# A change to a kernel

A Trainium2 kernel in raw Bass. Each change is traced through the code before it is run; then its result is given, and at the end why.

## The inputs

From the reference program:

~~~python
kernel_name = 'mk_audio_tower_d1_tok_audfeat512_r4_c9ef6a'
~~~

The reference program's inputs, by name, type and shape:

~~~text
x: float32 [32, 375, 128]
L0_tok_weight: float32 [128, 384]
L0_tok_bias: float32 [128]
L0_attn_W_qk: float32 [128, 128]
L0_attn_W_v: float32 [128, 128]
L0_attn_b_v: float32 [128]
L0_ffn_gate_weight: float32 [128, 16]
L0_ffn_w1: float32 [16, 128, 128]
L0_ffn_b1: float32 [16, 128]
L0_ffn_w2: float32 [16, 128, 128]
L0_ffn_b2: float32 [16, 128]
~~~

## The kernel

This version passes the check below. Parts that the changes do not touch are left out, as marked.

~~~python
from contextlib import ExitStack
import concourse.bass as bass
from concourse import mybir
F32 = mybir.dt.float32
BF16 = mybir.dt.bfloat16
I32 = mybir.dt.int32
U32 = mybir.dt.uint32
ALU = mybir.AluOpType
ACT = mybir.ActivationFunctionType
AX_X = mybir.AxisListType.X
P = 128
NEG = -3.0e38
class Step:
    def __init__(self, j, x, a, c, r, r_in_group, r_group, t, tables, f, f_group, expert, next_expert, next_group,
                 prepares):
        self.j, self.x, self.a, self.c, self.r, self.f = j, x, a, c, r, f
        self.t, self.tables = t, tables
        self.r_in_group, self.r_group, self.f_group = r_in_group, r_group, f_group
        self.expert, self.next_expert, self.next_group, self.prepares = expert, next_expert, next_group, prepares
def first(i):
    return isinstance(i, int) and i == 0
def audio_tower_block(nc, x, w_tok, b_tok, w_qk, w_v, b_v, w_gate, w1, b1, w2, b2, out, xn2_rows, slots_dram):
    B, NTOK, D = x.shape
    CTX = w_tok.shape[1] // D
    S = NTOK - CTX + 1
    E = w_gate.shape[1]
    CAP = S // E * 2
    TILES = -(-S // P)
    SP = TILES * P
    LAST = S - (TILES - 1) * P
    LASTX = NTOK - (TILES - 1) * P
    G = P // E
    GROUPS = B // G
    SLOTS = G * CAP
    ROUNDS = -(-CAP // 8)
    LAST_SLOTS = SLOTS - 2 * P
    PAIRS = E // 2
    NF = GROUPS * PAIRS
    SCALE = float(D) ** -0.5
    EPS = 1e-5
    SLOPE = 0.5
    GELU_C = 0.044715
    GELU_S = 0.7978845608028654
    RSQRT_MAGIC = 1597463007.0 + 0.5 * (2.0 ** 31 - 2.0 ** 23)
    assert TILES == 3 and D == P and G * E == P and SLOTS <= 3 * P and G == PAIRS
    XCOLS = (TILES - 1) * P + P + CTX - 1
    ROWS = [P, P, LAST_SLOTS]
    SW = [P * (t + 1) for t in range(TILES)]
    SO = [0, P, 3 * P]
    out_rows = out.rearrange("b s d -> (b s) d")
    x_rows = x.rearrange("b s d -> (b s) d")
    with ExitStack() as ctx:
        def sb(name, shape, dt=F32):
            return ctx.enter_context(nc.sbuf_tensor(name, shape, dt))
        def sem(name):
            return ctx.enter_context(nc.semaphore(name))
        ident = sb("ident", [P, P])
        dist_bias = sb("dist_bias", [P, TILES, SP])
# ... lines 59 to 65 left out
        w_gate_sb = sb("w_gate_sb", [P, E])
# ... lines 67 to 76 left out
        hres = sb("hres", [P, TILES, D])
# ... lines 78 to 80 left out
        probs = sb("probs", [P, 6 * P])
        row_max = sb("row_max", [P, TILES])
        neg_max = sb("neg_max", [P, TILES])
        row_sum = sb("row_sum", [P, TILES])
        row_inv = sb("row_inv", [P, TILES])
        probsT = sb("probsT", [P, 6, P])
        h2 = sb("h2", [P, TILES, D])
        xn2 = sb("xn2", [P, TILES, D])
# ... lines 89 to 93 left out
        xn2T = sb("xn2T", [P, SP])
        r_max = sb("r_max", [P, TILES, 1])
        r_exp = sb("r_exp", [P, TILES, E])
        r_sum = sb("r_sum", [P, TILES, 1])
        aff = sb("aff", [P, TILES, E, G])
        affT = sb("affT", [P, S])
        top_val = sb("top_val", [P, 8 * ROUNDS])
        top_idx = sb("top_idx", [P, 8 * ROUNDS], U32)
# ... lines 102 to 119 left out
        ps = [ctx.enter_context(nc.psum_tensor(f"bank{i}", [P, 512], F32)) for i in range(8)]
        ps_x = ps[1]
        ps_q = ps[0]
        ps_v = ps[2]
        ps_s = [ps[3], ps[4]]
# ... lines 125 to 136 left out
        x_vec = sem("x_vec")
        x_stats = sem("x_stats")
        h_kept = sem("h_kept")
        v_copied = sem("v_copied")
        a_vec = sem("a_vec")
        c_vec = sem("c_vec")
        rsqrt_vec = sem("rsqrt_vec")
# ... lines 144 to 154 left out
        s_done = sem("s_done")
        max_ready = sem("max_ready")
        exp_done = sem("exp_done")
        pT_done = sem("pT_done")
        pT_copied = sem("pT_copied")
        pv_done = sem("pv_done")
        attn_added = sem("attn_added")
        xn2_ready = sem("xn2_ready")
        rows_stored = sem("rows_stored")
        xn2_transposed = sem("xn2_transposed")
        xn2T_copied = sem("xn2T_copied")
        logits_done = sem("logits_done")
        logits_read = sem("logits_read")
        r_exp_done = sem("r_exp_done")
        r_vec = sem("r_vec")
        aff_ready = sem("aff_ready")
        aff_transposed = sem("aff_transposed")
        t_vec = sem("t_vec")
# ... lines 173 to 223 left out
        def split_bias(eng, cols, done, ready):
            raw, rows = bias_raw[:, cols], bias_rows[:, cols]
            p1, p2 = (bias_parts[:, k, cols] for k in range(2))
            eng.tensor_copy(p1, raw).then_inc(done, 1)
            eng.wait_ge(done, 1)
            eng.tensor_copy(rows[0:1, :], p1[0:1, :]).then_inc(done, 1)
            eng.wait_ge(done, 2)
            eng.tensor_tensor(raw, raw, p1, ALU.subtract).then_inc(done, 1)
            eng.wait_ge(done, 3)
            eng.tensor_copy(p2, raw).then_inc(done, 1)
            eng.wait_ge(done, 4)
            eng.tensor_copy(rows[32:33, :], p2[32:33, :]).then_inc(done, 1)
            eng.wait_ge(done, 5)
            eng.tensor_tensor(raw, raw, p2, ALU.subtract).then_inc(done, 1)
            eng.wait_ge(done, 6)
            eng.tensor_copy(rows[64:65, :], raw[64:65, :]).then_inc(ready, 1)
        def alone(eng):
            eng.sem_inc(spacer[0 if eng is nc.gpsimd else 1], 1)
        @block.sync
        def _(sp):
            def load_x(b):
                r = b * NTOK
                sp.dma_start(xs[:, 0:2, :], x_rows[bass.ds(r, 2 * P), :].rearrange("(t p) d -> p t d", p=P)) \
                    .then_inc(x_loaded, 16)
                sp.dma_start(xs[0:LASTX, 2, :], x_rows[bass.ds(r + 2 * P, LASTX), :]).then_inc(x_loaded, 16)
            def store_rows(b, in_group, g):
                for dst, r, src in ((out_rows, b * S, h2), (xn2_rows[g], in_group * S, xn2)):
                    sp.dma_start(dst[bass.ds(r, 2 * P), :].rearrange("(t p) d -> p t d", p=P), src[:, 0:2, :]) \
                        .then_inc(rows_stored, 16)
                    sp.dma_start(dst[bass.ds(r + 2 * P, LAST), :], src[0:LAST, 2, :]).then_inc(rows_stored, 16)
            def step(at):
                def load(weights, buf, loaded, half, used):
                    if at.f is not None:
                        sp.wait_ge(used, at.f * 2 + half + 1)
                    sp.dma_start(buf[half][:, :], weights[bass.ds(at.next_expert + half, 1)]
                                 .rearrange("a d n -> (a d) n")).then_inc(loaded[half], 16)
                if at.r is not None:
                    sp.wait_ge(xn2_ready, at.r + 1)
                    if not first(at.r):
                        sp.wait_ge(rows_stored, at.r * 64)
# ... lines 264 to 279 left out
            for dst, src in ((w_tok_raw[:, :], w_tok), (w_v_raw[:, :], w_v), (b1_raw[:, :], b1),
                             (w_qk_sb[:, :], w_qk), (w_gate_sb[:, :], w_gate)):
                sp.dma_start(dst, src).then_inc(consts_loaded, 16)
            sp.wait_ge(vec_setup, 2)
            for part in range(3):
                row = bias_raw[32 * part:32 * part + 1, :]
                for col, src in ((0, b_tok.rearrange("(a d) -> a d", a=1)), (D, b_v.rearrange("(a d) -> a d", a=1)),
                                 (2 * D, b2.rearrange("(a e) d -> a (e d)", a=1))):
                    sp.dma_start(row[:, col:col + src.shape[1]], src).then_inc(bias_loaded, 16)
            steps(sp, step)
            sp.wait_ge(scattered[1], NF * 48)
        @block.gpsimd
        def _(pool):
            pool.memset(ident[:, :], 0.0).then_inc(pool_setup, 1)
            pool.iota(slot_base_i[:, :], pattern=[[0, 1]], base=0, channel_multiplier=1).then_inc(pool_setup, 1)
            pool.wait_ge(pool_setup, 2)
            pool.affine_select(out=ident[:, :], in_=ident[:, :], compare_op=ALU.not_equal, fill=1.0, base=0,
                               pattern=[[-1, P]], channel_multiplier=1).then_inc(pool_setup, 1)
            pool.iota(dist_bias[:, :, :], pattern=[[-P, TILES], [1, SP]], base=0, channel_multiplier=-1,
                      allow_small_or_imprecise_dtypes=True).then_inc(pool_setup, 1)
            pool.wait_ge(pool_setup, 4)
            pool.tensor_scalar(dist_bias[:, :, :], dist_bias[:, :, :], SLOPE, None, ALU.mult).then_inc(pool_setup, 1)
            pool.wait_ge(pool_setup, 5)
            pool.affine_select(out=dist_bias[:, :, :], in_=dist_bias[:, :, :], compare_op=ALU.is_ge, fill=NEG, base=0,
                               pattern=[[P, TILES], [-1, SP]], channel_multiplier=1).then_inc(pool_setup, 1)
            pool.wait_ge(pool_setup, 6)
            pool.wait_ge(bias_loaded, 16 * 9)
            split_bias(pool, slice(2 * D, (2 + E) * D), pool_split, b2_ready)
            pool.wait_ge(b2_ready, 1)
            def gather(f, half, g):
                pool.wait_ge(gather_idx_ready[half], f + 1)
                if not first(f):
                    pool.wait_ge(xg_transposed, f * 2 - 1 + half)
                alone(pool)
                for tt in range(TILES):
                    n = ROWS[tt]
                    pool.indirect_dma_start(
                        out=xg[half][0:n, tt, :], out_offset=None, in_=xn2_rows[g],
                        in_offset=bass.IndirectOffsetOnAxis(ap=gather_idx[0:n, half, tt:tt + 1], axis=0)) \
                        .then_inc(gathered[half], 16)
# ... lines 320 to 334 left out
            def step(at):
                if at.tables is not None:
                    pool.wait_ge(rows_stored, 64 * G * (at.tables + 1))
                if at.prepares:
                    for half in range(2):
                        gather(0 if at.f is None else at.f + 1, half, at.next_group)
                if at.f is not None:
                    for half in range(2):
                        scatter(at.f, half)
# ... lines 344 to 347 left out
        def _(pe):
# ... lines 349 to 354 left out
            tr(ps[6][:, 0:P], w_v_raw[:, :], ident[:, :])
            tr(ps[6][:, P:P + E], b1_raw[:, :], ident[0:E, 0:E]).then_inc(weights_transposed, 1)
            pe.wait_ge(weights_ready, 1)
            def bias(out_ap, col, start):
                return mm(out_ap, ones_bf[:, 0:out_ap.shape[0]], bias_rows[:, col], start=start, stop=False)
            def step(at):
                x, a, c, r, t, f = at.x, at.a, at.c, at.r, at.t, at.f
                def gather_transpose(half):
                    pe.wait_ge(gathered[half], f * 48 + 48)
                    if not first(f):
                        pe.wait_ge(u_copied, f * 2 + half - 1)
                    for tt in range(TILES):
                        n = ROWS[tt]
                        last = tr(ps_f[half][:, tt * P:tt * P + n], xg[half][0:n, tt, :], ident[0:n, 0:n])
                    last.then_inc(xg_transposed, 1)
                def ffn1(half):
                    pe.wait_ge(xgT_copied, f * 2 + half + 1)
                    pe.wait_ge(w1_loaded[half], f * 16 + 16)
                    mm(ps_f[half][:, 0:SLOTS], w1_sb[half][:, :], xgT[half][:, :], start=True, stop=True).then_inc(ffn1_done, 1)
                def ffn2(half):
                    pe.wait_ge(hid_ready, f * 2 + half + 1)
                    pe.wait_ge(w2_loaded[half], f * 16 + 16)
                    if not (first(f) and half == 0):
                        pe.wait_ge(y_ready, f * 2 + half)
                    for tt in range(TILES):
                        n = ROWS[tt]
                        tile = ps_y[0:n, tt * P:(tt + 1) * P]
                        bias(tile, bass.ds((at.expert + half + 2) * D, D), True)
                        last = mm(tile, hidT[half][:, tt * P:tt * P + n], w2_sb[half][:, :], start=False, stop=True)
                    last.then_inc(ffn2_done, 1)
# ... lines 385 to 394 left out
                    last.then_inc(xn_transposed, 1)
                if c is not None:
                    pe.wait_ge(exp_done, c * 3 + 3)
                    if at.tables is not None:
                        pe.wait_ge(t_vec, 18 * at.tables + 1)
                    for tt in range(TILES):
                        bank, off = (ps_s[0], SO[tt]) if tt < 2 else (ps_s[1], 0)
                        for k in range(tt + 1):
                            last = tr(bank[:, off + k * P:off + (k + 1) * P],
                                      probs[:, SO[tt] + k * P:SO[tt] + (k + 1) * P], ident[:, :])
                        if tt > 0:
                            last.then_inc(pT_done, 1)
                if x is not None:
                    pe.wait_ge(x_loaded, x * 32 + 32)
                    if not first(x):
                        pe.wait_ge(relu_done, x)
# ... lines 411 to 413 left out
                    last.then_inc(x_transposed, 1)
                if f is not None:
                    ffn1(0)
                if a is not None:
                    pe.wait_ge(xnT_copied, a + 1)
                    mm(ps_q[:, 0:SP], w_qk_sb[:, :], xnT[:, :], start=True, stop=True).then_inc(q_done, 1)
                if f is not None:
                    ffn1(1)
                if c is not None:
                    pe.wait_ge(v_copied, c + 1)
                    pe.wait_ge(pT_copied, c * 2 + 2)
                    for tt in range(TILES):
                        for k in range(tt + 1):
# ... lines 427 to 429 left out
                if at.tables is not None:
                    pe.wait_ge(slots_loaded, 16 * (at.tables + 1))
                    if f is not None and not first(f):
                        pe.wait_ge(y_ready, f * 2)
# ... lines 434 to 449 left out
                if f is not None:
                    if at.tables is not None:
                        pe.wait_ge(tab_ready, at.tables + 1)
                    if first(f):
                        pe.wait_ge(b2_ready, 1)
                    ffn2(0)
                if a is not None:
                    pe.wait_ge(q_copied, a + 1)
                    if c is not None:
                        pe.wait_ge(pT_copied, c * 2 + 2)
                    for tt in range(TILES):
                        bank, off = (ps_s[0], SO[tt]) if tt < 2 else (ps_s[1], 0)
                        last = mm(bank[:, off:off + SW[tt]], qT[:, tt * P:(tt + 1) * P], xnT[:, 0:SW[tt]],
                                  start=True, stop=True)
                        if tt > 0:
                            last.then_inc(s_done, 1)
                if f is not None:
                    ffn2(1)
                if r is not None:
                    pe.wait_ge(xn2_ready, r + 1)
                    if c is not None:
                        pe.wait_ge(attn_added, c + 1)
                    for tt in range(TILES):
                        last = tr(ps_v[:, tt * P:(tt + 1) * P], xn2[:, tt, :], ident[:, :])
                    last.then_inc(xn2_transposed, 1)
                if r is not None:
                    pe.wait_ge(xn2T_copied, r + 1)
                    for tt in range(TILES):
                        last = mm(ps_v[:, SP + tt * E:SP + (tt + 1) * E], xn2T[:, tt * P:(tt + 1) * P],
                                  w_gate_sb[:, :], start=True, stop=True)
                    last.then_inc(logits_done, 1)
                if t is not None:
                    pe.wait_ge(aff_ready, G * (t + 1))
                    if a is not None:
                        pe.wait_ge(max_ready, a + 1)
                    for tt in range(TILES):
                        n = P if tt < TILES - 1 else LAST
                        last = tr(ps_s[1][:, tt * P:tt * P + n], aff[0:n, tt, :, :].rearrange("p e g -> p (e g)"),
                                  ident[0:n, 0:n])
                    last.then_inc(aff_transposed, 1)
                if a is not None:
                    if r is not None:
                        pe.wait_ge(logits_read, r + 1)
                    elif c is not None:
                        pe.wait_ge(attn_added, c + 1)
                    for tt in range(TILES):
                        tile = ps_v[:, tt * P:(tt + 1) * P]
# ... lines 497 to 501 left out
        def _(act):
            A = nc.scalar.activation
            act.wait_ge(weights_transposed, 1)
            A(w_tokT[:, :], ps[5][:, 0:CTX * D], ACT.Copy)
            A(w_vT[:, :], ps[6][:, 0:P], ACT.Copy)
            A(b1T[:, :], ps[6][:, P:P + E], ACT.Copy).then_inc(weights_ready, 1)
            def step(at):
                x, a, c, r, f = at.x, at.a, at.c, at.r, at.f
                def copy_gathered(half):
                    act.wait_ge(xg_transposed, f * 2 + half + 1)
                    A(xgT[half][:, :], ps_f[half][:, 0:SLOTS], ACT.Copy, scale=0.5).then_inc(xgT_copied, 1)
                def bias(half):
                    act.wait_ge(ffn1_done, f * 2 + half + 1)
                    act.wait_ge(pair_ready, f + 1)
                    if not first(f):
                        act.wait_ge(hid_ready, f * 2 + half - 1)
                    A(u[half][:, :], ps_f[half][:, 0:SLOTS], ACT.Identity, bias=half_b1[:, half:half + 1]) \
                        .then_inc(u_copied, 1)
                def square(half):
                    act.wait_ge(u_copied, f * 2 + half + 1)
                    A(u_sq[half][:, :], u[half][:, :], ACT.Square, scale=2.0 * GELU_C ** 0.5).then_inc(u_squared, 1)
                def tanh(half):
                    act.wait_ge(gelu_in_ready, f * 2 + half + 1)
                    A(tanh_out[half][:, :], gelu_in[half][:, :], ACT.Tanh, scale=2.0 * GELU_S).then_inc(tanh_done, 1)
                def weigh(half):
                    act.wait_ge(ffn2_done, f * 2 + half + 1)
                    act.wait_ge(table_ready, f + 1)
                    if not first(f):
                        act.wait_ge(scattered[half], f * 48)
                    for tt in range(TILES):
                        n = ROWS[tt]
                        last = A(y[half][0:n, tt, :], ps_y[0:n, tt * P:(tt + 1) * P], ACT.Copy,
                                 scale=gate[0:n, tt, half:half + 1])
                    last.then_inc(y_ready, 1)
# ... lines 536 to 539 left out
                if a is not None:
                    act.wait_ge(xn_transposed, a + 1)
                    A(xnT[:, :], ps_q[:, 0:SP], ACT.Copy).then_inc(xnT_copied, 1)
                if c is not None:
                    for i in range(2):
                        act.wait_ge(pT_done, c * 2 + i + 1)
                        A(probsT[:, 3 * i:3 * i + 3, :].rearrange("p a b -> p (a b)"), ps_s[i][:, 0:SP],
                          ACT.Copy).then_inc(pT_copied, 1)
                if f is not None:
                    bias(0)
                if f is not None:
                    square(0)
                if x is not None:
                    act.wait_ge(x_transposed, x + 1)
                    A(xT[:, 0:NTOK], ps_x[:, 0:NTOK], ACT.Copy).then_inc(xT_copied, 1)
                if f is not None:
                    bias(1)
                if f is not None:
                    square(1)
                if a is not None:
                    act.wait_ge(q_done, a + 1)
                    A(qT[:, :], ps_q[:, 0:SP], ACT.Copy, scale=SCALE).then_inc(q_copied, 1)
                if f is not None:
                    tanh(0)
                if f is not None:
                    tanh(1)
                if x is not None:
                    act.wait_ge(conv_done, x + 1)
                    if a is not None:
                        act.wait_ge(h_kept, a + 1)
                    A(h[:, :, :].rearrange("p a b -> p (a b)"), ps_x[:, 0:SP], ACT.Relu).then_inc(relu_done, 1)
                if f is not None:
                    weigh(0)
                if a is not None:
                    act.wait_ge(max_ready, a + 1)
                    for tt in range(TILES):
                        tile = probs[:, SO[tt]:SO[tt] + SW[tt]]
                        A(tile, tile, ACT.Exp, bias=neg_max[:, tt:tt + 1],
                          accum_out=row_sum[:, tt:tt + 1]).then_inc(exp_done, 1)
                if f is not None:
                    weigh(1)
                if r is not None:
                    act.wait_ge(xn2_transposed, r + 1)
                    A(xn2T[:, :], ps_v[:, 0:SP], ACT.Copy).then_inc(xn2T_copied, 1)
                if r is not None:
                    act.wait_ge(logits_read, r + 1)
                    A(r_exp[:, :, :], r_exp[:, :, :], ACT.Exp).then_inc(r_exp_done, 1)
                if a is not None:
                    act.wait_ge(v_done, a + 1)
                    A(v[:, :, :].rearrange("p a b -> p (a b)"), ps_v[:, 0:SP], ACT.Copy).then_inc(v_copied, 1)
            steps(act, step)
        @block.vector
        def _(dve):
            V = nc.vector
# ... lines 594 to 601 left out
            dve.wait_ge(vec_setup, 7)
            V.tensor_scalar(slot_base[:, :], slot_base_i[:, :], float(S), None, ALU.mult).then_inc(vec_setup, 1)
            dve.wait_ge(vec_setup, 8)
            dve.wait_ge(bias_loaded, 16 * 9)
            split_bias(V, slice(0, 2 * D), vec_split, bias_ready)
            dve.wait_ge(weights_ready, 1)
            def chain(sem_, base):
                count = [0]
                def add(ins):
                    count[0] += 1
                    ins.then_inc(sem_, 1)
                def link(ins, single=False):
                    add(ins)
                    dve.wait_ge(sem_, base + count[0])
                    if single:
                        alone(dve)
                return link, add
            def row_stats(link, src, side):
                for tt in range(TILES):
                    last = V.bn_stats(stats[:, side, tt, :], src[:, tt, :])
                link(last, single=True)
                for tt in range(TILES):
                    last = V.bn_aggr(mv[:, side * TILES + tt, :], stats[:, side, tt, :])
                return last
            def step(at):
                x, a, c, r, t, f = at.x, at.a, at.c, at.r, at.t, at.f
                def next_indices(half):
                    if f is not None:
                        dve.wait_ge(gathered[half], f * 48 + 48)
                        alone(dve)
                    V.tensor_copy(gather_idx[:, half, :], tab_idx[:, :, bass.ds(at.next_expert + half, 1)]
                                  .rearrange("p a e -> p (a e)")).then_inc(gather_idx_ready[half], 1)
                def make_tables(g):
                    if f is not None:
                        dve.wait_ge(table_ready, f + 1)
                    dve.wait_ge(tab_transposed, g + 1)
                    tab = ps_y[:, 0:TILES * 2 * E].rearrange("p (a w e) -> p a w e", a=TILES, w=2)
                    V.tensor_copy(tab_idx[:, :, :], tab[:, :, 0, :])
                    V.tensor_copy(tab_gate[:, :, :], tab[:, :, 1, :]).then_inc(tab_ready, 1)
                    dve.wait_ge(tab_ready, g + 1)
                def scatter_table():
                    if not first(f):
                        dve.wait_ge(scattered[1], f * 48)
                        dve.wait_ge(y_ready, f * 2)
                        alone(dve)
                    V.tensor_copy(gate[:, :, :], tab_gate[:, :, bass.ds(at.expert, 2)])
                    V.tensor_scalar(scatter_idx[:, :, :], tab_idx[:, :, bass.ds(at.expert, 2)],
                                    float(at.f_group * G * S), None, ALU.add).then_inc(table_ready, 1)
                def gelu_argument(half):
                    dve.wait_ge(u_squared, f * 2 + half + 1)
                    V.scalar_tensor_tensor(gelu_in[half][:, :], u_sq[half][:, :], 1.0, u[half][:, :], ALU.add, ALU.mult) \
                        .then_inc(gelu_in_ready, 1)
                def hidden(half):
                    dve.wait_ge(tanh_done, f * 2 + half + 1)
                    if not first(f):
                        dve.wait_ge(ffn2_done, f * 2 + half - 1)
                    V.scalar_tensor_tensor(hidT[half][:, :], tanh_out[half][:, :], 1.0, u[half][:, :], ALU.add, ALU.mult) \
                        .then_inc(hid_ready, 1)
                def rsqrt(i):
                    if i:
                        dve.wait_ge(rsqrt_vec, at.j * 9 + i)
                    if i == 0:
                        ins = V.tensor_scalar(nv[:, :], mv[:, :, 1], EPS, -0.5, ALU.add, ALU.mult)
                    elif i == 1:
                        ins = V.tensor_scalar(rstd[:, :].bitcast(U32), nv[:, :].bitcast(U32), -0.5, RSQRT_MAGIC,
                                              ALU.mult, ALU.add)
                    elif i in (2, 6):
                        ins = V.tensor_tensor(sq[:, :], rstd[:, :], rstd[:, :], ALU.mult)
                    elif i in (3, 7):
                        ins = V.scalar_tensor_tensor(sq[:, :], sq[:, :], 1.0 if i == 3 else 3.375, nv[:, :],
                                                     ALU.mult, ALU.mult)
                    elif i == 4:
                        ins = V.scalar_tensor_tensor(sq[:, :], sq[:, :], 5.0 / 3.0, sq[:, :], ALU.add, ALU.mult)
                    else:
                        ins = V.scalar_tensor_tensor(rstd[:, :], sq[:, :], 1.25 if i == 5 else 2.25, rstd[:, :],
                                                     ALU.add, ALU.mult)
                    ins.then_inc(rsqrt_vec, 1)
                def normalise(src, dst, side):
                    for tt in range(TILES):
                        k = side * TILES + tt
                        last = V.tensor_scalar(dst[:, tt, :], src[:, tt, :], mv[:, k, 0:1], rstd[:, k:k + 1],
                                               ALU.subtract, ALU.mult)
                    return last
                norms = x is not None or c is not None
                clink, cadd = chain(c_vec, None if c is None else c * 3)
                rlink, radd = chain(r_vec, None if r is None else r * 3)
                alink, aadd = chain(a_vec, a)
                xlink, xadd = chain(x_vec, x)
                if f is not None:
                    V.tensor_scalar(half_b1[:, :], b1T[:, bass.ds(at.expert, 2)], 0.5, None, ALU.mult) \
                        .then_inc(pair_ready, 1)
                if f is not None:
                    gelu_argument(0)
                if c is not None:
                    dve.wait_ge(exp_done, c * 3 + 3)
                    clink(V.reciprocal(row_inv[:, :], row_sum[:, :]))
                    dve.wait_ge(pv_done, c + 1)
                    if not first(c):
                        dve.wait_ge(rows_stored, c * 64)
                    for tt in range(TILES):
                        last = V.scalar_tensor_tensor(h2[:, tt, :], ps_v[:, tt * P:(tt + 1) * P],
                                                      row_inv[:, tt:tt + 1], hres[:, tt, :], ALU.mult, ALU.add)
                    last.then_inc(attn_added, 1)
                    dve.wait_ge(attn_added, c + 1)
                    alone(dve)
                if a is not None:
                    V.tensor_copy(hres[:, :, :], h[:, :, :]).then_inc(h_kept, 1)
                if c is not None:
                    cadd(row_stats(clink, h2, 1))
                if f is not None:
                    scatter_table()
                if at.tables is not None:
                    make_tables(at.tables)
                if at.prepares:
                    next_indices(0)
                    next_indices(1)
                if f is not None:
                    hidden(0)
                if f is not None:
                    gelu_argument(1)
                if f is not None:
                    hidden(1)
                if x is not None:
                    dve.wait_ge(relu_done, x + 1)
                    alone(dve)
                    row_stats(xlink, h, 0).then_inc(x_stats, 1)
                if a is not None:
                    for tt in range(TILES):
                        bank, off = (ps_s[0], SO[tt]) if tt < 2 else (ps_s[1], 0)
                        dve.wait_ge(s_done, a * 2 + 1 + (tt == 2))
                        alone(dve)
                        last = V.tensor_tensor_reduce(
                            out=probs[:, SO[tt]:SO[tt] + SW[tt]], in0=bank[:, off:off + SW[tt]],
                            in1=dist_bias[:, tt, 0:SW[tt]], scale=1.0, scalar=NEG, op0=ALU.add, op1=ALU.max,
                            accum_out=row_max[:, tt:tt + 1])
                    alink(last)
                    V.tensor_scalar(neg_max[:, :], row_max[:, :], -1.0, None, ALU.mult).then_inc(max_ready, 1)
                if norms:
                    if x is not None:
                        dve.wait_ge(x_stats, x + 1)
                    if c is not None:
                        dve.wait_ge(c_vec, c * 3 + 3)
                    rsqrt(0)
                    rsqrt(1)
                    rsqrt(2)
                if r is not None:
                    logits = ps_v[:, SP:SP + TILES * E].rearrange("p (a e) -> p a e", a=TILES)
                    dve.wait_ge(logits_done, r + 1)
                    radd(V.tensor_reduce(r_max[:, :, 0], logits, AX_X, ALU.max))
                if norms:
                    rsqrt(3)
                if r is not None:
                    dve.wait_ge(r_vec, r * 3 + 1)
                    V.tensor_tensor(r_exp[:, :, :], logits, r_max[:, :, :].to_broadcast([P, TILES, E]),
                                    ALU.subtract).then_inc(logits_read, 1)
                if norms:
                    rsqrt(4)
                    rsqrt(5)
                    rsqrt(6)
                    rsqrt(7)
                if r is not None:
                    dve.wait_ge(r_exp_done, r + 1)
                    radd(V.tensor_reduce(r_sum[:, :, 0], r_exp[:, :, :], AX_X, ALU.add))
                if norms:
                    rsqrt(8)
                if r is not None:
                    dve.wait_ge(r_vec, r * 3 + 2)
                    rlink(V.reciprocal(r_sum[:, :, :], r_sum[:, :, :]))
                    V.tensor_tensor(aff[:, :, :, bass.ds(at.r_in_group, 1)].rearrange("p a e g -> p a (e g)"),
                                    r_exp[:, :, :], r_sum[:, :, :].to_broadcast([P, TILES, E]), ALU.mult) \
                        .then_inc(aff_ready, 1)
                if norms:
                    dve.wait_ge(rsqrt_vec, at.j * 9 + 9)
                if x is not None:
                    if not first(x):
                        dve.wait_ge(xn_transposed, x)
                    normalise(h, xn, 0).then_inc(xn_ready, 1)
                if c is not None:
                    if not first(c):
                        dve.wait_ge(xn2_transposed, c)
                    normalise(h2, xn2, 1).then_inc(xn2_ready, 1)
                if t is not None:
                    tlink, tadd = chain(t_vec, t * 18)
                    dve.wait_ge(aff_transposed, t + 1)
                    tlink(V.tensor_copy(affT[:, :], ps_s[1][:, 0:S]))
                    for k in range(ROUNDS):
                        top = top_val[:, 8 * k:8 * k + 8]
                        tlink(V.max(top, affT[:, :]))
                        place = V.max_index(top_idx[:, 8 * k:8 * k + 8], top, affT[:, :])
                        if k < ROUNDS - 1:
                            tadd(place)
                            tlink(V.match_replace(affT[:, :], top, affT[:, :], -1.0))
                        else:
                            tlink(place)
                    if t > 0:
                        dve.wait_ge(slots_stored, 16 * t)
                    V.tensor_scalar(slots[:, 0, :], top_idx[:, 0:CAP], slot_base[:, 0:1], None, ALU.add)
                    V.tensor_copy(slots[:, 1, :], top_val[:, 0:CAP]).then_inc(slots_ready, 1)
            steps(dve, step)
_INS = ["x", "L0_tok_weight", "L0_tok_bias", "L0_attn_W_qk", "L0_attn_W_v", "L0_attn_b_v", "L0_ffn_gate_weight",
        "L0_ffn_w1", "L0_ffn_b1", "L0_ffn_w2", "L0_ffn_b2"]
def kernel(**inputs):
# ... lines 804 to 809 left out
    for name in _INS:
        a = _np.ascontiguousarray(inputs[name])
        arrays[f"in_{name}"] = a
        args.append(nc.dram_tensor(f"in_{name}", a.shape, _mybir.dt.from_np(a.dtype), kind="ExternalInput").ap())
# ... lines 814 to 817 left out
    out = nc.dram_tensor("out_0", (batch, rows, d), f32, kind="ExternalOutput").ap()
    group = 128 // experts
    xn2_rows = [nc.dram_tensor(f"xn2_rows_{i}", (group * rows, d), f32).ap() for i in range(batch // group)]
    slots_dram = nc.dram_tensor("slots_scratch", (2, 128, rows // experts * 2), f32).ap()
# ... lines 822 to 825 left out
~~~

## The check

Each version is built for the chip and then run in the instruction-level simulator with its race detector on. The run must end, and the outputs must be finite and agree with the reference within bounds. A version can fail by a data race, a semaphore race, a deadlock, NaN or inf, wrong values, a read of memory that it has not written, or a refusal by the build. The simulator fills memory that was never written with NaN and refuses most reads of bytes that still belong to an earlier tile.

## Change 1, to the kernel above

~~~diff
--- before.py
+++ after.py
@@ -395,8 +395,6 @@
                     last.then_inc(xn_transposed, 1)
                 if c is not None:
                     pe.wait_ge(exp_done, c * 3 + 3)
-                    if at.tables is not None:
-                        pe.wait_ge(t_vec, 18 * at.tables + 1)
                     for tt in range(TILES):
                         bank, off = (ps_s[0], SO[tt]) if tt < 2 else (ps_s[1], 0)
                         for k in range(tt + 1):
@@ -404,6 +402,14 @@
                                       probs[:, SO[tt] + k * P:SO[tt] + (k + 1) * P], ident[:, :])
                         if tt > 0:
                             last.then_inc(pT_done, 1)
+                if r is not None:
+                    pe.wait_ge(xn2_ready, r + 1)
+                    pe.wait_ge(attn_added, r + 1)
+                    if c is not None:
+                        pe.wait_ge(v_copied, c + 1)
+                    for tt in range(TILES):
+                        last = tr(ps_v[:, tt * P:(tt + 1) * P], xn2[:, tt, :], ident[:, :])
+                    last.then_inc(xn2_transposed, 1)
                 if x is not None:
                     pe.wait_ge(x_loaded, x * 32 + 32)
                     if not first(x):
@@ -414,11 +420,28 @@
                     last.then_inc(x_transposed, 1)
                 if f is not None:
                     ffn1(0)
+                if r is not None:
+                    pe.wait_ge(xn2T_copied, r + 1)
+                    if not first(r):
+                        pe.wait_ge(logits_read, r)
+                    for tt in range(TILES):
+                        last = mm(ps_v[:, SP + tt * E:SP + (tt + 1) * E], xn2T[:, tt * P:(tt + 1) * P],
+                                  w_gate_sb[:, :], start=True, stop=True)
+                    last.then_inc(logits_done, 1)
                 if a is not None:
                     pe.wait_ge(xnT_copied, a + 1)
                     mm(ps_q[:, 0:SP], w_qk_sb[:, :], xnT[:, :], start=True, stop=True).then_inc(q_done, 1)
                 if f is not None:
                     ffn1(1)
+                if t is not None:
+                    pe.wait_ge(aff_ready, G * (t + 1))
+                    if c is not None:
+                        pe.wait_ge(pT_copied, c * 2 + 2)
+                    for tt in range(TILES):
+                        n = P if tt < TILES - 1 else LAST
+                        last = tr(ps_s[1][:, tt * P:tt * P + n], aff[0:n, tt, :, :].rearrange("p e g -> p (e g)"),
+                                  ident[0:n, 0:n])
+                    last.then_inc(aff_transposed, 1)
                 if c is not None:
                     pe.wait_ge(v_copied, c + 1)
                     pe.wait_ge(pT_copied, c * 2 + 2)
@@ -457,6 +480,8 @@
                     pe.wait_ge(q_copied, a + 1)
                     if c is not None:
                         pe.wait_ge(pT_copied, c * 2 + 2)
+                    if t is not None:
+                        pe.wait_ge(t_vec, 18 * t + 1)
                     for tt in range(TILES):
                         bank, off = (ps_s[0], SO[tt]) if tt < 2 else (ps_s[1], 0)
                         last = mm(bank[:, off:off + SW[tt]], qT[:, tt * P:(tt + 1) * P], xnT[:, 0:SW[tt]],
@@ -465,32 +490,8 @@
                             last.then_inc(s_done, 1)
                 if f is not None:
                     ffn2(1)
-                if r is not None:
-                    pe.wait_ge(xn2_ready, r + 1)
+                if a is not None:
                     if c is not None:
-                        pe.wait_ge(attn_added, c + 1)
-                    for tt in range(TILES):
-                        last = tr(ps_v[:, tt * P:(tt + 1) * P], xn2[:, tt, :], ident[:, :])
-                    last.then_inc(xn2_transposed, 1)
-                if r is not None:
-                    pe.wait_ge(xn2T_copied, r + 1)
-                    for tt in range(TILES):
-                        last = mm(ps_v[:, SP + tt * E:SP + (tt + 1) * E], xn2T[:, tt * P:(tt + 1) * P],
-                                  w_gate_sb[:, :], start=True, stop=True)
-                    last.then_inc(logits_done, 1)
-                if t is not None:
-                    pe.wait_ge(aff_ready, G * (t + 1))
-                    if a is not None:
-                        pe.wait_ge(max_ready, a + 1)
-                    for tt in range(TILES):
-                        n = P if tt < TILES - 1 else LAST
-                        last = tr(ps_s[1][:, tt * P:tt * P + n], aff[0:n, tt, :, :].rearrange("p e g -> p (e g)"),
-                                  ident[0:n, 0:n])
-                    last.then_inc(aff_transposed, 1)
-                if a is not None:
-                    if r is not None:
-                        pe.wait_ge(logits_read, r + 1)
-                    elif c is not None:
                         pe.wait_ge(attn_added, c + 1)
                     for tt in range(TILES):
                         tile = ps_v[:, tt * P:(tt + 1) * P]
@@ -545,6 +546,9 @@
                         act.wait_ge(pT_done, c * 2 + i + 1)
                         A(probsT[:, 3 * i:3 * i + 3, :].rearrange("p a b -> p (a b)"), ps_s[i][:, 0:SP],
                           ACT.Copy).then_inc(pT_copied, 1)
+                if r is not None:
+                    act.wait_ge(xn2_transposed, r + 1)
+                    A(xn2T[:, :], ps_v[:, 0:SP], ACT.Copy).then_inc(xn2T_copied, 1)
                 if f is not None:
                     bias(0)
                 if f is not None:
@@ -559,6 +563,9 @@
                 if a is not None:
                     act.wait_ge(q_done, a + 1)
                     A(qT[:, :], ps_q[:, 0:SP], ACT.Copy, scale=SCALE).then_inc(q_copied, 1)
+                if r is not None:
+                    act.wait_ge(logits_read, r + 1)
+                    A(r_exp[:, :, :], r_exp[:, :, :], ACT.Exp).then_inc(r_exp_done, 1)
                 if f is not None:
                     tanh(0)
                 if f is not None:
@@ -578,12 +585,6 @@
                           accum_out=row_sum[:, tt:tt + 1]).then_inc(exp_done, 1)
                 if f is not None:
                     weigh(1)
-                if r is not None:
-                    act.wait_ge(xn2_transposed, r + 1)
-                    A(xn2T[:, :], ps_v[:, 0:SP], ACT.Copy).then_inc(xn2T_copied, 1)
-                if r is not None:
-                    act.wait_ge(logits_read, r + 1)
-                    A(r_exp[:, :, :], r_exp[:, :, :], ACT.Exp).then_inc(r_exp_done, 1)
                 if a is not None:
                     act.wait_ge(v_done, a + 1)
                     A(v[:, :, :].rearrange("p a b -> p (a b)"), ps_v[:, 0:SP], ACT.Copy).then_inc(v_copied, 1)
@@ -605,21 +606,12 @@
             dve.wait_ge(bias_loaded, 16 * 9)
             split_bias(V, slice(0, 2 * D), vec_split, bias_ready)
             dve.wait_ge(weights_ready, 1)
-            def chain(sem_, base):
-                count = [0]
-                def add(ins):
-                    count[0] += 1
-                    ins.then_inc(sem_, 1)
-                def link(ins, single=False):
-                    add(ins)
-                    dve.wait_ge(sem_, base + count[0])
-                    if single:
-                        alone(dve)
-                return link, add
-            def row_stats(link, src, side):
+            def row_stats(src, side, done, count):
                 for tt in range(TILES):
                     last = V.bn_stats(stats[:, side, tt, :], src[:, tt, :])
-                link(last, single=True)
+                last.then_inc(done, 1)
+                dve.wait_ge(done, count)
+                alone(dve)
                 for tt in range(TILES):
                     last = V.bn_aggr(mv[:, side * TILES + tt, :], stats[:, side, tt, :])
                 return last
@@ -682,117 +674,133 @@
                         last = V.tensor_scalar(dst[:, tt, :], src[:, tt, :], mv[:, k, 0:1], rstd[:, k:k + 1],
                                                ALU.subtract, ALU.mult)
                     return last
-                norms = x is not None or c is not None
-                clink, cadd = chain(c_vec, None if c is None else c * 3)
-                rlink, radd = chain(r_vec, None if r is None else r * 3)
-                alink, aadd = chain(a_vec, a)
-                xlink, xadd = chain(x_vec, x)
+                norms = True if x is not None or c is not None else None
+                logits = ps_v[:, SP:SP + TILES * E].rearrange("p (a e) -> p a e", a=TILES)
+                def add_bias(tt):
+                    bank, off = (ps_s[0], SO[tt]) if tt < 2 else (ps_s[1], 0)
+                    dve.wait_ge(s_done, a * 2 + 1 + (tt == 2))
+                    alone(dve)
+                    return V.tensor_tensor_reduce(
+                        out=probs[:, SO[tt]:SO[tt] + SW[tt]], in0=bank[:, off:off + SW[tt]],
+                        in1=dist_bias[:, tt, 0:SW[tt]], scale=1.0, scalar=NEG, op0=ALU.add, op1=ALU.max,
+                        accum_out=row_max[:, tt:tt + 1])
                 if f is not None:
                     V.tensor_scalar(half_b1[:, :], b1T[:, bass.ds(at.expert, 2)], 0.5, None, ALU.mult) \
                         .then_inc(pair_ready, 1)
-                if f is not None:
-                    gelu_argument(0)
+                if at.prepares and at.tables is None:
+                    next_indices(0)
+                    next_indices(1)
+                if r is not None:
+                    dve.wait_ge(logits_done, r + 1)
+                    V.tensor_reduce(r_max[:, :, 0], logits, AX_X, ALU.max).then_inc(r_vec, 1)
                 if c is not None:
                     dve.wait_ge(exp_done, c * 3 + 3)
-                    clink(V.reciprocal(row_inv[:, :], row_sum[:, :]))
+                    V.reciprocal(row_inv[:, :], row_sum[:, :]).then_inc(c_vec, 1)
+                if r is not None:
+                    dve.wait_ge(r_vec, r * 3 + 1)
+                    V.tensor_tensor(r_exp[:, :, :], logits, r_max[:, :, :].to_broadcast([P, TILES, E]),
+                                    ALU.subtract).then_inc(logits_read, 1)
+                if f is not None:
+                    gelu_argument(0)
+                if f is not None:
+                    scatter_table()
+                if r is not None:
+                    dve.wait_ge(r_exp_done, r + 1)
+                    V.tensor_reduce(r_sum[:, :, 0], r_exp[:, :, :], AX_X, ALU.add).then_inc(r_vec, 1)
+                if at.tables is not None:
+                    make_tables(at.tables)
+                    next_indices(0)
+                    next_indices(1)
+                if r is not None:
+                    dve.wait_ge(r_vec, r * 3 + 2)
+                    V.reciprocal(r_sum[:, :, :], r_sum[:, :, :]).then_inc(r_vec, 1)
+                if f is not None:
+                    gelu_argument(1)
+                if r is not None:
+                    dve.wait_ge(r_vec, r * 3 + 3)
+                    V.tensor_tensor(aff[:, :, :, bass.ds(at.r_in_group, 1)].rearrange("p a e g -> p a (e g)"),
+                                    r_exp[:, :, :], r_sum[:, :, :].to_broadcast([P, TILES, E]), ALU.mult) \
+                        .then_inc(aff_ready, 1)
+                if f is not None:
+                    hidden(0)
+                if t is not None:
+                    dve.wait_ge(aff_transposed, t + 1)
+                    V.tensor_copy(affT[:, :], ps_s[1][:, 0:S]).then_inc(t_vec, 1)
+                if c is not None:
                     dve.wait_ge(pv_done, c + 1)
+                    dve.wait_ge(c_vec, c * 3 + 1)
                     if not first(c):
                         dve.wait_ge(rows_stored, c * 64)
                     for tt in range(TILES):
                         last = V.scalar_tensor_tensor(h2[:, tt, :], ps_v[:, tt * P:(tt + 1) * P],
                                                       row_inv[:, tt:tt + 1], hres[:, tt, :], ALU.mult, ALU.add)
                     last.then_inc(attn_added, 1)
+                if f is not None:
+                    hidden(1)
+                if a is not None:
+                    if c is not None:
+                        dve.wait_ge(attn_added, c + 1)
+                    V.tensor_copy(hres[:, :, :], h[:, :, :]).then_inc(h_kept, 1)
+                if c is not None:
                     dve.wait_ge(attn_added, c + 1)
                     alone(dve)
-                if a is not None:
-                    V.tensor_copy(hres[:, :, :], h[:, :, :]).then_inc(h_kept, 1)
-                if c is not None:
-                    cadd(row_stats(clink, h2, 1))
-                if f is not None:
-                    scatter_table()
-                if at.tables is not None:
-                    make_tables(at.tables)
-                if at.prepares:
-                    next_indices(0)
-                    next_indices(1)
-                if f is not None:
-                    hidden(0)
-                if f is not None:
-                    gelu_argument(1)
-                if f is not None:
-                    hidden(1)
+                    row_stats(h2, 1, c_vec, c * 3 + 2).then_inc(c_vec, 1)
                 if x is not None:
                     dve.wait_ge(relu_done, x + 1)
                     alone(dve)
-                    row_stats(xlink, h, 0).then_inc(x_stats, 1)
-                if a is not None:
-                    for tt in range(TILES):
-                        bank, off = (ps_s[0], SO[tt]) if tt < 2 else (ps_s[1], 0)
-                        dve.wait_ge(s_done, a * 2 + 1 + (tt == 2))
-                        alone(dve)
-                        last = V.tensor_tensor_reduce(
-                            out=probs[:, SO[tt]:SO[tt] + SW[tt]], in0=bank[:, off:off + SW[tt]],
-                            in1=dist_bias[:, tt, 0:SW[tt]], scale=1.0, scalar=NEG, op0=ALU.add, op1=ALU.max,
-                            accum_out=row_max[:, tt:tt + 1])
-                    alink(last)
-                    V.tensor_scalar(neg_max[:, :], row_max[:, :], -1.0, None, ALU.mult).then_inc(max_ready, 1)
-                if norms:
+                    row_stats(h, 0, x_vec, x + 1).then_inc(x_stats, 1)
+                if norms is not None:
                     if x is not None:
                         dve.wait_ge(x_stats, x + 1)
                     if c is not None:
                         dve.wait_ge(c_vec, c * 3 + 3)
                     rsqrt(0)
+                if a is not None:
+                    add_bias(0)
+                if norms is not None:
                     rsqrt(1)
+                if a is not None:
+                    add_bias(1)
+                if norms is not None:
                     rsqrt(2)
-                if r is not None:
-                    logits = ps_v[:, SP:SP + TILES * E].rearrange("p (a e) -> p a e", a=TILES)
-                    dve.wait_ge(logits_done, r + 1)
-                    radd(V.tensor_reduce(r_max[:, :, 0], logits, AX_X, ALU.max))
-                if norms:
+                if a is not None:
+                    add_bias(2).then_inc(a_vec, 1)
+                if norms is not None:
                     rsqrt(3)
-                if r is not None:
-                    dve.wait_ge(r_vec, r * 3 + 1)
-                    V.tensor_tensor(r_exp[:, :, :], logits, r_max[:, :, :].to_broadcast([P, TILES, E]),
-                                    ALU.subtract).then_inc(logits_read, 1)
-                if norms:
+                if a is not None:
+                    dve.wait_ge(a_vec, a + 1)
+                    V.tensor_scalar(neg_max[:, :], row_max[:, :], -1.0, None, ALU.mult).then_inc(max_ready, 1)
+                if norms is not None:
                     rsqrt(4)
                     rsqrt(5)
                     rsqrt(6)
                     rsqrt(7)
-                if r is not None:
-                    dve.wait_ge(r_exp_done, r + 1)
-                    radd(V.tensor_reduce(r_sum[:, :, 0], r_exp[:, :, :], AX_X, ALU.add))
-                if norms:
                     rsqrt(8)
-                if r is not None:
-                    dve.wait_ge(r_vec, r * 3 + 2)
-                    rlink(V.reciprocal(r_sum[:, :, :], r_sum[:, :, :]))
-                    V.tensor_tensor(aff[:, :, :, bass.ds(at.r_in_group, 1)].rearrange("p a e g -> p a (e g)"),
-                                    r_exp[:, :, :], r_sum[:, :, :].to_broadcast([P, TILES, E]), ALU.mult) \
-                        .then_inc(aff_ready, 1)
-                if norms:
+                if c is not None:
                     dve.wait_ge(rsqrt_vec, at.j * 9 + 9)
+                    if not first(c):
+                        dve.wait_ge(xn2_transposed, c)
+                    normalise(h2, xn2, 1).then_inc(xn2_ready, 1)
                 if x is not None:
+                    dve.wait_ge(rsqrt_vec, at.j * 9 + 9)
                     if not first(x):
                         dve.wait_ge(xn_transposed, x)
                     normalise(h, xn, 0).then_inc(xn_ready, 1)
-                if c is not None:
-                    if not first(c):
-                        dve.wait_ge(xn2_transposed, c)
-                    normalise(h2, xn2, 1).then_inc(xn2_ready, 1)
                 if t is not None:
-                    tlink, tadd = chain(t_vec, t * 18)
-                    dve.wait_ge(aff_transposed, t + 1)
-                    tlink(V.tensor_copy(affT[:, :], ps_s[1][:, 0:S]))
+                    seen = [t * 18 + 1]
+                    def link(ins):
+                        ins.then_inc(t_vec, 1)
+                        seen[0] += 1
+                    dve.wait_ge(t_vec, seen[0])
                     for k in range(ROUNDS):
                         top = top_val[:, 8 * k:8 * k + 8]
-                        tlink(V.max(top, affT[:, :]))
-                        place = V.max_index(top_idx[:, 8 * k:8 * k + 8], top, affT[:, :])
+                        link(V.max(top, affT[:, :]))
+                        dve.wait_ge(t_vec, seen[0])
+                        link(V.max_index(top_idx[:, 8 * k:8 * k + 8], top, affT[:, :]))
                         if k < ROUNDS - 1:
-                            tadd(place)
-                            tlink(V.match_replace(affT[:, :], top, affT[:, :], -1.0))
-                        else:
-                            tlink(place)
+                            dve.wait_ge(t_vec, seen[0])
+                            link(V.match_replace(affT[:, :], top, affT[:, :], -1.0))
+                        dve.wait_ge(t_vec, seen[0])
                     if t > 0:
                         dve.wait_ge(slots_stored, 16 * t)
                     V.tensor_scalar(slots[:, 0, :], top_idx[:, 0:CAP], slot_base[:, 0:1], None, ALU.add)
~~~

### Trace

1. The diff hunk by hunk.
- PE: drops `t_vec >= 18*at.tables + 1` ahead of the probs transposes (ps_s).
- PE: moves the xn2 transposes (ps_v columns 0:384) to just after the probs transposes, with waits on xn2_ready, attn_added r+1 and v_copied c+1.
- PE: moves the gate logits (ps_v from column SP=384) behind ffn1(0), with waits on xn2T_copied and `logits_read >= r`. Moves the aff transposes (ps_s[1]) behind ffn1(1), ahead of the PV matmuls.
- PE: the score matmuls gain `t_vec >= 18*t + 1`. The v matmuls lose `logits_read >= r+1` and keep attn_added c+1.
- ACT: the xn2T copy and r_exp Exp move earlier.
- DVE: chain() is replaced by direct increments. The router chain moves to the front, affT copy to mid-step, and add_bias is interleaved with rsqrt.

2. Sizes. `G * E == P` and `G == PAIRS = E/2` give E=16, G=8. Logits fill ps_v columns 384:432, within the 512 of one bank, the same bank as columns 0:384. The full step schedule is left out. xn2 is normalised at the end of step c, and the old h2 wait `rows_stored, c*64` together with the old `attn_added, c+1` in front of r's transposes indicate r = c-1.

3. Semaphore counts. c_vec: reciprocal 3c+1, last bn_stats 3c+2, last bn_aggr 3c+3; the waits ask for 3c+1, 3c+2 and 3c+3. r_vec: r_max 3r+1, r_sum 3r+2, reciprocal 3r+3, matching its waits. x_vec: x+1. a_vec: a+1. t_vec: affT copy 1, then with ROUNDS=6 five rounds of 3 and one of 2, so 1+15+2 = 18. That agrees with the 18 used as base, and `seen` starts at t*18+1.

4. Is ps_s[1] still protected without the tables wait? At step t, PE writes aff there after pT_copied 2c+2. DVE copies it and raises t_vec to 18t+1, and score matmuls in the same step wait for that. If a is None, no scores are written and no c follows in the next step. `pe.wait_ge(t_vec, 18 * t + 1)` closes this.

5. Can the new orders deadlock? DVE's router chain opens with `logits_done, r+1`. PE needs xn2_ready from the preceding step, ffn1(0) and xn2T_copied. ACT reaches that copy after xnT and the pT copies, which need only earlier PE work. DVE then needs r_exp_done. ACT reaches Exp through bias(0), bias(1), squares and qT, which need pair_ready (already raised), ffn1_done and q_done; PE issues both ahead of the aff transposes. So r_exp is reachable.

6. Could the aff wait cycle? PE waits `aff_ready, G*(t+1)` before PV. DVE reaches aff after gelu_argument(1), which needs u_squared from ffn1(1), already issued by PE. A cycle would need make_tables in the same step, as it waits tab_transposed, issued after PV. The old wait `18*at.tables+1` at the start of a tables step, while its aff transpose would come at that step's end, shows that t precedes the tables step. No cycle appears.

7. Buffer reuse. xn2: `xn2_transposed, c` covers c-1. The xn2T rewrite waits for xn2_transposed r+1, and the Trainium skill's tensor-engine page says matmuls finish in program order, so logits r-1 have finished reading. hres is overwritten after attn_added c+1. row_sum is rewritten by Exp only after max_ready, later than the reciprocal in DVE's strict FIFO. probs is rewritten after s_done, behind the transposes that read it. These hold.

8. ps_v at the start of the step. The transposes of r wait v_copied c+1, so ACT's copy of v has finished, and attn_added r+1, so DVE's h2 read has finished. Logits then wait for xn2T_copied, so ACT no longer reads the bank. Previous logits readers are covered by DVE order before attn_added. Closed for those writers.

9. What about DVE's logits reads against the next PE writer? Formerly the next ps_v writes after logits were v matmuls, behind `logits_read, r+1`. Now the order in a middle step, such as r=1, c=2, a=3, t=None, is: logits with `logits_done`, q matmul, ffn1(1) where `f` is not None, then PV into ps_v columns 0:384. PV's printed waits are `v_copied, c+1` = 3 and `pT_copied, c*2+2` = 6. Lines 427 to 429 follow its loop headers and are left out.

10. Does anything between imply logits_read 2? The q matmul waits xnT_copied 4, an ACT copy placed before the xn2T copy. ffn1(1) waits xgT_copied and w1_loaded; xgT_copied depends on gathered transposes and the ACT copy, whose placement is left out. v_copied 3 is from the preceding step. pT_copied 6 precedes the xn2T copy. None of these shown waits follows DVE's `V.tensor_reduce(r_max...)` or the subtract reading `logits`. DVE even waits exp_done and issues reciprocal between its two reads. Only a t step orders them, through aff_ready.

11. Do disjoint columns rescue it? Columns 0:384 and 384:432 of fp32 do not overlap, so values are intact in a byte view. But the Trainium skill's PSUM page says a TensorE write and VectorE read in one bank and quadrant collide even at disjoint columns, and asks for a guard by bank. Both use all 128 partitions. The wait for attn_added on v matmuls comes after PV and cannot protect it. This pair is unordered.

12. Remaining places. add_bias(0) waits s_done 2a+1, raised after both tiles of bank ps_s[0]; add_bias(2) uses ps_s[1] with 2a+2. ACT's v copy comes after v_done, and v matmuls follow attn_added, which is after DVE's logits reads in order. Operand types and memories are the former ones, so no new legality question arises.

13. Weighing. Counts, deadlock paths and byte reuse close. One fault remains: PV writes bank ps_v while the logits of r may still be read there, in every step with both r and c but no t. The q and ffn1(1) matmuls in between may hide it in time, yet no printed wait orders it. The forecast is a data race as a PSUM bank conflict, with doubt as to whether disjoint columns are reported.

Verdict before the run: it fails with a data race (chance of passing: 36 in 100).

### Result

The version failed with a data race.

~~~text
PsumBankConflict: PSUM bank conflict (core 0): DVE READ(bank2) and the earlier PE WRITE(bank2) both use PSUM bank 2, partitions 0-31, and nothing orders them: the earlier instruction is PE instruction #113 and engine DVE is only synchronized with PE instructions through #106.
Prior Instruction I-1695 :  PE Matmult out=[dt.float32@bank2_set+256:[[512, 128], [1, 128]]] in=[dt.float32@v_set+256:[[384, 128], [1, 128]], dt.float32@probsT_set+640:[[768, 128], [1, 128]]] start_tensor_calc=False stop_tensor_calc=True tile_size=(128, 128) tile_position=(0, 0)  update:S[pv_done]++1
Current Instruction I-4423 : DVE TensorReduce wait:S[logits_done]>=R[DVE_tmp_4420] out=[dt.float32@r_max_set:[[3, 128], [1, 3]]] in=[dt.float32@bank2_set+384:[[512, 128], [16, 3], [1, 16]]] op=AluOpType.max axis=AxisListType.X  update:S[r_vec]++1
~~~

## Trying a fix

Steps 9 to 11 and 13 found this fault. PE #113 is the PV matmul with `pv_done`; DVE, synchronized through #106, reads logits of bank2 in the `r_max` reduce. PV must wait for `logits_read`, which also covers the later subtract.

~~~diff
--- before.py
+++ after.py
@@ -445,4 +445,6 @@
                 if c is not None:
                     pe.wait_ge(v_copied, c + 1)
+                    if r is not None:
+                        pe.wait_ge(logits_read, r + 1)
                     pe.wait_ge(pT_copied, c * 2 + 2)
                     for tt in range(TILES):
~~~

`logits_read` reaches `r + 1` only after both reads of the logits, so PV then has bank2 free. DVE reaches that increment before any wait for PV, needing `logits_done` and the earlier step's `exp_done`, so no cycle shows. The next increment needs later PE work, so the exact count is safe. A second bank conflict or a deadlock resting on left-out lines is the remaining risk, and it looks moderate. Chance of passing: 82 in 100.

The patched version passed the check.

The run confirms that the wait for `logits_read` before PV removes the reported conflict, and that no deadlock appears in the simulator; the patched version was not run on a chip. The patch cures the fault and keeps the moved router work. It gives up the overlap of PV with DVE's two reads of the logits. In a step with `t` whose `r` is the last of the group (the step schedule is left out), the wait adds nothing, since `aff_ready` already follows both reads. The try's list of what DVE needs ahead of the increment leaves out `gathered`, which `next_indices` waits for in some steps; that count is raised by the gathers of `f`.

## Why change 1 failed

The rule is from the Trainium skill's PSUM page: a TensorE write and a VectorE read in one bank and quadrant collide when they overlap in time, even at disjoint columns. Before the change, the h2 ops (`attn_added`) consumed PV's result before the logits were written, and the next `ps_v` writers, the v matmuls, waited for `logits_read` r+1. Overlap on a chip (not run) would raise the error and may return wrong reads.

The trace in hindsight. The forecast of a data race was right. Steps 9 to 11 decided it, and they hold.

Steps 2, 6 and 10 rest partly on left-out lines. Step 13's doubt is settled: the check reports disjoint columns of one bank. The pass of the patched version supports the absence of a deadlock from the moved waits, in the simulator.

To carry over. When work on one PSUM bank is reordered, list the accesses of TensorE, ScalarE and VectorE that share the bank and a quadrant, reads included, and find what orders each pair from two different engines, even where the columns are disjoint.
